# A change to a kernel

A Trainium2 kernel in raw Bass. Each change is traced through the code before it is run; then its result is given, and at the end why.

## The inputs

From the reference program:

~~~python
kernel_name = 'mk_hybrid_d1_jaxref_r8_e00b52'
~~~

The reference program's inputs, by name, type and shape:

~~~text
L0_attn_a_x: float32 [8, 512, 128]
L0_attn_a_w_qkv: float32 [3072, 128]
L0_attn_a_w_fproj: float32 [64, 32]
L0_attn_a_b_fproj: float32 [64]
L0_attn_a_w_out: float32 [128, 1024]
L0_attn_a_b_out: float32 [128]
L0_attn_b_wq: float32 [128, 128]
L0_attn_b_bq: float32 [128]
L0_attn_b_wk: float32 [128, 128]
L0_attn_b_bk: float32 [128]
L0_attn_b_wv: float32 [128, 128]
L0_attn_b_bv: float32 [128]
L0_attn_b_wo: float32 [128, 128]
L0_attn_b_bo: float32 [128]
L0_ffn_w1: float32 [512, 128]
L0_ffn_b1: float32 [512]
L0_ffn_w2: float32 [128, 512]
L0_ffn_b2: float32 [128]
~~~

## The kernel

This version passes the check below. Parts that the changes do not touch are left out, as marked.

~~~python
from contextlib import ExitStack
import numpy as np
import concourse.bass as bass
from concourse import mybir
F32 = mybir.dt.float32
F16 = mybir.dt.float16
ALU = mybir.AluOpType
ACT = mybir.ActivationFunctionType
AX = mybir.AxisListType
P = 128
BATCH, SEQ, DIM = 8, 512, 128
TOKENS = BATCH * SEQ
# ... lines 13 to 18 left out
A_HEADS, A_HEAD = 16, 64
# ... lines 20 to 24 left out
B_HEADS, B_HEAD, CHUNK = 16, 8, 128
CHUNKS = SEQ // CHUNK
B_GROUPS = B_HEADS // 4
# ... lines 28 to 30 left out
def at_least(eng, sem, value):
    if not isinstance(value, int) or value > 0:
        eng.wait_ge(sem, value)
# ... lines 34 to 36 left out
    def sb(self, name, shape, dt):
        return self.ctx.enter_context(self.nc.sbuf_tensor(f"{self.tag}_{name}", shape, dt))
    def ps(self, name, shape):
        return self.ctx.enter_context(self.nc.psum_tensor(f"{self.tag}_{name}", shape, F32))
    def sem(self, name):
        return self.ctx.enter_context(self.nc.semaphore(f"{self.tag}_{name}"))
class Norm:
# ... lines 44 to 60 left out
    def dve_moments(self, dve, n, x4):
# ... lines 62 to 66 left out
        dve.tensor_tensor(self.apart[:], st[:, :, 1], st[:, :, 4], ALU.subtract).then_inc(self.moment_steps, 1)
        dve.tensor_tensor(self.squares[:], st[:, :, 2], st[:, :, 5], ALU.add).then_inc(self.moment_steps, 1)
        dve.wait_ge(self.moment_steps, 6 * n + 3)
        dve.tensor_scalar(self.mean[:], self.mean[:], 0.5, None, ALU.mult).then_inc(self.moment_steps, 1)
        dve.scalar_tensor_tensor(out=self.apart[:], in0=self.apart[:], scalar=half / 2.0, in1=self.apart[:],
                                 op0=ALU.mult, op1=ALU.mult).then_inc(self.moment_steps, 1)
# ... lines 73 to 75 left out
        dve.tensor_scalar(self.var_eps[:], self.squares[:], 1.0 / DIM, EPS, ALU.mult,
# ... lines 77 to 80 left out
    def dve_apply(self, dve, n, x4):
        dve.wait_ge(self.rstd_ready, n + 1)
        for t in range(TPB):
            dve.tensor_scalar(self.normed[:, t, :], x4[:, t, :], self.mean[:, t:t + 1], self.rstd[:, t:t + 1],
                              ALU.subtract, ALU.mult).then_inc(self.normed_ready, 1)
# ... lines 86 to 90 left out
    def act_hi(self, act, n, hi):
        act.wait_ge(self.turned, n + 1)
        act.activation(hi, self.bank[:], ACT.Copy).then_inc(self.hi_ready, 1)
    def dve_lo(self, dve, n, hi, lo):
        dve.wait_ge(self.hi_ready, n + 1)
        dve.tensor_tensor(lo, self.bank[:], hi, ALU.subtract).then_inc(self.xt_ready, 1)
# ... lines 97 to 100 left out
def prepare(nc, d, x_all, ident, minus_half, wa, wf, wb):
    SLICE = 5 * A_INNER // BLOCKS
    with ExitStack() as ctx:
# ... lines 104 to 106 left out
        fourier = s.sb("fourier", [2 * FREQS, SEQ], F32)
# ... lines 108 to 118 left out
        tables_b = ("bias_k", "bias_q", "bias_v", "bias_o", "lower_rows", "head_rows", "mean_select", "causal",
                    "own_head")
        turn_bank = s.ps("turn_bank", [P, BLOCK])
        four_bank = s.ps("four_bank", [P, SEQ])
        alpha_bank = s.ps("alpha_bank", [P, SEQ])
# ... lines 124 to 146 left out
        def _(sp):
            for to, name in ((ident, "ident"), (b_out, "b_out_a"), (fourier, "fourier"), (w_four, "w_four"),
                             (b_four, "b_four")):
                sp.dma_start(to[:], d[name]).then_inc(consts_in, 16)
# ... lines 151 to 154 left out
            for to, name in ((wo_raw, "wo_a"), (w1_raw, "w1"), (w1t_raw, "w1t"), (w2t_raw, "w2t"), (wf["b1"], "b1"),
                             (wf["b2"], "b2")):
                sp.dma_start(to[:], d[name]).then_inc(later_in, 16)
            for name, to in raw_b.items():
                sp.dma_start(to[:], d[f"w{name}_b"]).then_inc(later_in, 16)
# ... lines 160 to 163 left out
        def _(dve):
# ... lines 165 to 181 left out
            dve.tensor_scalar(wa["four"][:, 0, :], wa["four"][:, 1, :], A_SCALE, None, ALU.mult).then_inc(done, 1)
            dve.wait_ge(later_in, LATER)
            dve.scalar_tensor_tensor(out=w2_abs[:], in0=w2t_raw[:], scalar=-1.0, in1=w2t_raw[:], op0=ALU.mult,
# ... lines 185 to 192 left out
            dve.scalar_tensor_tensor(out=wf["sign1"][:], in0=w1t_raw[:], scalar=0.0, in1=below[:, 0, :],
                                     op0=ALU.is_gt, op1=ALU.subtract).then_inc(done, 1)
            dve.scalar_tensor_tensor(out=s2_flat, in0=w2_flat, scalar=0.0, in1=below[:, 1, :],
                                     op0=ALU.is_gt, op1=ALU.subtract).then_inc(done, 1)
            dve.wait_ge(alpha1_sum, 1)
            dve.tensor_scalar(wf["alpha1"][:], wf["alpha1"][:], 1.0 / DIM, None, ALU.mult).then_inc(done, 1)
            dve.tensor_scalar(wb["bias_q"][:], wb["bias_q"][:], B_SCALE, None, ALU.mult).then_inc(done, 1)
            for n, (raw, hi, lo) in enumerate(to_split):
                dve.wait_ge(other_hi_ready, n + 1)
                dve.scalar_tensor_tensor(out=lo[:], in0=raw[:], scalar=WSCALE, in1=hi[:], op0=ALU.mult,
                                         op1=ALU.subtract).then_inc(done, 1)
# ... lines 204 to 206 left out
        def _(pool):
            def add_bias(n):
                pool.wait_ge(norm.normed_ready, TPB * n + TPB)
                x4 = x_all[:, bass.ds(n * TPB, TPB), :]
                pool.tensor_tensor(x4, x4, b_out[:].unsqueeze(1).to_broadcast([P, TPB, DIM]),
                                   ALU.add).then_inc(bias_added, 1)
            def split(n):
# ... lines 214 to 216 left out
                pool.tensor_tensor(w_lo[:, at], w_raw[:, at], w_hi[:, at], ALU.subtract).then_inc(w_split, 1)
# ... lines 218 to 227 left out
        def _(act):
# ... lines 229 to 231 left out
            for n in range(BLOCKS):
                at = slice(n * SLICE, (n + 1) * SLICE)
                norm.act_hi(act, n, wa["xt_hi"][:, n * BLOCK:(n + 1) * BLOCK])
                act.activation(w_hi[:, at], w_raw[:, at], ACT.Copy, scale=WSCALE).then_inc(w_hi_ready, 1)
                act.wait_ge(w_hi_ready, n + 1)
                act.activation(w_raw[:, at], w_raw[:, at], ACT.Copy, scale=WSCALE).then_inc(w_scaled, 1)
            act.wait_ge(four_mm, 1)
            act.activation(wa["four"][:, 1, :], four_bank[:], ACT.Identity, bias=b_four[:, 0:1]).then_inc(four_k_ready, 1)
            act.wait_ge(later_in, LATER)
            for raw, hi, _ in to_split:
                act.activation(hi[:], raw[:], ACT.Copy, scale=WSCALE).then_inc(other_hi_ready, 1)
# ... lines 243 to 253 left out
def attention_a(nc, x_all, ident, wa):
# ... lines 255 to 260 left out
    with ExitStack() as ctx:
        s = Space(nc, ctx, "ah")
        cos_part = s.sb("cos_part", [P, 2, SEQ], F32)
        sin_part = s.sb("sin_part", [P, 2, SEQ], F32)
        rot_hi = s.sb("rot_hi", [P, 2, SEQ], F16)
        rot_lo = s.sb("rot_lo", [P, 2, SEQ], F16)
        k_stack = s.sb("k_stack", [P, 2, 2, SEQ], F16)
        qh_stack = s.sb("qh_stack", [P, 2, 2, SEQ], F16)
        ql_stack = s.sb("ql_stack", [P, 2, 2, SEQ], F16)
        v_full = s.sb("v_full", [P, SEQ], F32)
# ... lines 271 to 273 left out
        probs = s.sb("probs", [P, 2, HQ, SEQ], F32)
# ... lines 275 to 278 left out
        ot_hi = s.sb("ot_hi", [P, SEQ], F16)
        ot_lo = s.sb("ot_lo", [P, SEQ], F16)
        scores = s.ps("scores", [P, 2, HQ, SEQ])
        pt = s.ps("pt", [P, TPB, HQ * P])
        pv = s.ps("pv", [P, 4, P])
        side = s.ps("side", [P, SEQ])
        scores_ready = s.sem("scores_ready")
# ... lines 286 to 343 left out
        def _(sp):
            def stack(n, par):
                for which in (0, 1):
                    sp.wait_ge(rot_split[which], n + 1)
                    if not isinstance(n, int) or n > 1:
                        sp.wait_ge(scores_ready, 4 * n - 4)
                    for h in range(2):
                        own = slice(h * A_HEAD, (h + 1) * A_HEAD)
                        for half in range(2):
                            to = slice(half * A_HEAD, (half + 1) * A_HEAD)
                            if which == 0:
                                sp.dma_start(qh_stack[to, par, h, :], rot_hi[own, 0, :]).then_inc(stacked[0], 16)
                                sp.dma_start(ql_stack[to, par, h, :], rot_lo[own, 0, :]).then_inc(stacked[0], 16)
                            else:
                                part = rot_lo if half else rot_hi
                                sp.dma_start(k_stack[to, par, h, :], part[own, 1, :]).then_inc(stacked[1], 16)
            def ahead():
                stack(0, 0)
                stack(1, 1)
            def step(g, par):
                if not is_last(g, 2):
                    stack(g + 2, par)
# ... lines 366 to 369 left out
        def _(pe):
            def project(kind, n):
                w = bass.ds(n % A_PAIRS * P, P)
                x = bass.ds(n // A_PAIRS * SEQ, SEQ)
                three_products(pe, side[:], w_hi[:, kind, w], w_lo[:, kind, w], xt_hi[:, x],
                               xt_lo[:, x]).then_inc(side_ready, 1)
            def project_v(n):
                w = bass.ds(n % A_PAIRS * P, P)
                for t in range(TPB):
                    x = bass.ds(n // A_PAIRS * SEQ + t * P, P)
                    done = three_products(pe, side[:, t * P:(t + 1) * P], xt_hi[:, x], xt_lo[:, x],
                                          w_hi[:, V, w], w_lo[:, V, w])
                done.then_inc(side_ready, 1)
            def score(g, par, u):
# ... lines 384 to 387 left out
                at_least(pe, exp_ready, HQ * (4 * g + u - 1))
                for t in range(HQ):
                    q = slice((half * HQ + t) * P, (half * HQ + t + 1) * P)
                    pe.matmul(scores[:, u % 2, t, :], qh_stack[:, par, h, q], k_stack[:, par, h, :],
                              start=True, stop=False)
                    done = pe.matmul(scores[:, u % 2, t, :], ql_stack[:, par, h, q], k_stack[:, par, h, :],
                                     start=False, stop=True)
                done.then_inc(scores_ready, 1)
            def turn(g, u):
                pe.wait_ge(exp_ready, HQ * (4 * g + u + 1))
                at_least(pe, pt_split, 4 * g + u)
# ... lines 399 to 403 left out
            def values(g, par, u):
# ... lines 405 to 408 left out
                at_least(pe, pv_taken, 4 * g + u)
# ... lines 410 to 418 left out
            def turn_out(p, par):
                pe.wait_ge(pv_taken, 4 * p + 4)
                for t in range(TPB):
                    done = pe.transpose(side[:, t * P:(t + 1) * P], heads_out[:, par, t, :], ident[:])
                done.then_inc(side_ready, 1)
            def project_out(p):
# ... lines 425 to 428 left out
                for t in range(TPB):
                    tok = slice(t * P, (t + 1) * P)
                    done = three_products(pe, side[:, tok], ot_hi[:, tok], ot_lo[:, tok], o_hi, o_lo)
# ... lines 432 to 478 left out
            def ahead():
                for n in (0, 1):
                    for which, (cos_kind, sin_kind) in enumerate(((Q, QR), (K, KR))):
                        at_least(pe, side_copied, 2 * n + which)
# ... lines 483 to 496 left out
        def _(act):
            def exps(g, u):
                act.wait_ge(max_ready, 4 * g + u + 1)
                at_least(act, pt_ready, 4 * g + u - 1)
                for t in range(HQ):
                    act.activation(probs[:, u % 2, t, :], scores[:, u % 2, t, :], ACT.Exp,
                                   bias=neg_max[:, u % 2, t:t + 1]).then_inc(exp_ready, 1)
            def probs_hi(g, u):
                act.wait_ge(pt_ready, 4 * g + u + 1)
                at_least(act, pv_ready, 4 * g + u - 1)
                act.activation(pt_hi[:, u % 2, :, :], pt[:], ACT.Copy).then_inc(pt_hi_ready, 1)
            def copy_rotated(which, n, count):
                act.wait_ge(side_ready, count + 1)
                at_least(act, rot_split[which], n)
                act.activation(sin_part[:, which, :], side[:], ACT.Copy).then_inc(side_copied, 1)
            def rotated_hi(which, n):
                act.wait_ge(rotated[which], n + 1)
                at_least(act, stacked[which], 16 * (Q_COPIES, K_COPIES)[which] * n)
                act.activation(rot_hi[:, which, :], cos_part[:, which, :], ACT.Copy).then_inc(rot_hi_ready[which], 1)
            def value_full(n, count):
                act.wait_ge(side_ready, count + 1)
                at_least(act, v_split, n)
                act.activation(v_full[:], side[:], ACT.Copy, scale=1.0 / WSCALE).then_inc(v_copied, 1)
            def value_hi(n, par):
                act.wait_ge(v_copied, n + 1)
                at_least(act, pv_ready, 4 * n - 4)
                act.activation(v_hi[:, par, :, :, 0:A_HEAD], v_full[:].rearrange("p (t h c) -> p t h c", t=TPB, h=2),
                               ACT.Copy).then_inc(v_hi_ready, 1)
            def out_hi(p, count):
                act.wait_ge(side_ready, count + 1)
                act.activation(ot_hi[:], side[:], ACT.Copy).then_inc(ot_hi_ready, 1)
# ... lines 528 to 530 left out
            def step(g, par):
                for u in range(4):
# ... lines 533 to 535 left out
                    if u == 2 and not is_last(g):
                        value_full(g + 1, side_count(g, "v"))
# ... lines 538 to 544 left out
            def ahead():
# ... lines 546 to 551 left out
                value_full(0, 8)
# ... lines 553 to 556 left out
        def _(pool):
            def rotate(which, n, cos_count):
                pool.wait_ge(side_copied, 2 * n + which + 1)
                pool.tensor_tensor(sin_part[:, which, :], sin_part[:, which, :], sin[:, which, :],
                                   ALU.mult).then_inc(sin_steps[which], 1)
# ... lines 562 to 568 left out
            def value_lo(n, par):
                pool.wait_ge(v_hi_ready, n + 1)
                pool.tensor_tensor(v_lo[:, par, :, :, :].rearrange("p t h c -> p (t h) c"),
                                   v_full[:].rearrange("p (a c) -> p a c", c=A_HEAD),
                                   v_hi[:, par, :, :, 0:A_HEAD].rearrange("p t h c -> p (t h) c"),
                                   ALU.subtract).then_inc(v_split, 1)
            def rotated_lo(which, n):
                pool.wait_ge(rot_hi_ready[which], n + 1)
                pool.tensor_tensor(rot_lo[:, which, :], cos_part[:, which, :], rot_hi[:, which, :],
                                   ALU.subtract).then_inc(rot_split[which], 1)
# ... lines 579 to 595 left out
        def _(dve):
            def maxima(g, u):
                dve.wait_ge(scores_ready, 4 * g + u + 1)
                at_least(dve, exp_ready, HQ * (4 * g + u - 1))
                dve.tensor_reduce(neg_max[:, u % 2, :], scores[:, u % 2, :, :], AX.X, ALU.max,
                                  negate=True).then_inc(max_ready, 1)
            def probs_lo(g, u):
                dve.wait_ge(pt_hi_ready, 4 * g + u + 1)
                dve.tensor_tensor(pt_lo[:, u % 2, :, :], pt[:], pt_hi[:, u % 2, :, :],
                                  ALU.subtract).then_inc(pt_split, 1)
            def normalise(g, par, u):
# ... lines 607 to 610 left out
                dve.tensor_tensor(heads_out[:, par, half * HQ:(half + 1) * HQ, h * A_HEAD:(h + 1) * A_HEAD],
                                  pv[:, 0:HQ, 0:A_HEAD],
                                  inv_sum[:, u % 2, :].unsqueeze(2).to_broadcast([P, HQ, A_HEAD]),
                                  ALU.mult).then_inc(pv_taken, 1)
            def times_cos(which, n, count):
                dve.wait_ge(side_ready, count + 1)
                at_least(dve, rot_split[which], n)
                dve.tensor_tensor(cos_part[:, which, :], side[:], cos[:, which, :], ALU.mult).then_inc(side_taken, 1)
            def out_lo(p):
                dve.wait_ge(ot_hi_ready, p + 1)
                dve.tensor_tensor(ot_lo[:], side[:], ot_hi[:], ALU.subtract).then_inc(ot_split, 1)
            def add_out(p, count, before):
# ... lines 623 to 625 left out
                dve.scalar_tensor_tensor(out=x4, in0=side[:], scalar=1.0 / WSCALE, in1=x4, op0=ALU.mult,
# ... lines 627 to 664 left out
def feed_forward(nc, x_all, ident, minus_half, w, tag):
    with ExitStack() as ctx:
# ... lines 667 to 731 left out
        def _(act):
            def activate(n, par):
                at_least(act, down_free, n)
                for j in range(HT):
                    act.wait_ge(up_ready, HT * n + j + 1)
                    act.activation(hidden[:, par, j, :], up[:, j, :], ACT.Gelu, bias=w["b1"][:, j:j + 1],
                                   scale=w["alpha1"][:, j:j + 1]).then_inc(gelu_ready, 1)
                    act.wait_ge(gelu_ready, HT * n + j + 1)
                    act.activation(hidden_hi[:, par, j, :], hidden[:, par, j, :], ACT.Copy).then_inc(hidden_hi_ready, 1)
# ... lines 741 to 750 left out
        def _(pool):
            def split(n, par):
                for j in range(HT):
                    pool.wait_ge(hidden_hi_ready, HT * n + j + 1)
                    pool.tensor_tensor(hidden_lo[:, par, j, :], hidden[:, par, j, :], hidden_hi[:, par, j, :],
                                       ALU.subtract).then_inc(hidden_split, 1)
# ... lines 757 to 766 left out
        def _(dve):
            def combine(n):
# ... lines 769 to 771 left out
                dve.tensor_tensor(scaled[:], down[:], w["alpha2"][:].unsqueeze(1).to_broadcast([P, TPB, DIM]),
                                  ALU.mult).then_inc(down_free, 1)
                dve.tensor_tensor(x4, x4, w["b2"][:].unsqueeze(1).to_broadcast([P, TPB, DIM]),
# ... lines 775 to 778 left out
            def lower(n, par):
                norm.dve_lo(dve, n, xt_hi[:, par, :], xt_lo[:, par, :])
            def step(n, par):
                if has(n + 2):
                    lower(n + 2, par)
# ... lines 784 to 791 left out
            for n in range(3):
                norm.dve_apply(dve, n, x_block(n))
                norm.dve_moments(dve, n + 1, x_block(n + 1))
                if n < 2:
                    lower(n, n)
            steps(dve, step)
def attention_b(nc, x_all, ident, minus_half, w):
    SEQS = BATCH
    UNITS = 2 * CHUNKS
    UH = B_HEADS // 2
    VC = B_HEAD + 1
    INTER = B_HEADS * CHUNKS
    SIDE = ("xt", "k0", "k1", "k2", "k3", "q0", "q1", "q2", "q3", "km", "v", "si", "vm", "ot", "op", "at", "io")
    ACT_TAKES = ("k0", "k1", "k2", "k3", "q0", "q1", "q2", "q3", "io")
    OUTPUT = ("ot", "op")
    with ExitStack() as ctx:
        s = Space(nc, ctx, "b")
        xt_hi = s.sb("xt_hi", [P, SEQ], F16)
        xt_lo = s.sb("xt_lo", [P, SEQ], F16)
# ... lines 811 to 818 stand in the diff
        km_full = s.sb("km_full", [P, B_GROUPS, CHUNKS], F32)
        km_lower = s.sb("km_lower", [P, B_GROUPS, CHUNKS], F16)
        km_stack = s.sb("km_stack", [P, B_GROUPS, CHUNKS], F16)
        km_heads = s.sb("km_heads", [P, B_GROUPS, 4, CHUNKS], F16)
        v_full = s.sb("v_full", [P, CHUNKS, DIM], F32)
        v_hi = s.sb("v_hi", [P, 2, CHUNKS, B_HEADS, VC], F16)
        v_lo = s.sb("v_lo", [P, 2, CHUNKS, B_HEADS, B_HEAD], F16)
        vm_full = s.sb("vm_full", [INTER, DIM], F32)
        vm_hi = s.sb("vm_hi", [INTER, DIM], F16)
        vm_lo = s.sb("vm_lo", [INTER, DIM], F16)
        inter = s.sb("inter", [P, CHUNKS * INTER], F32)
        inter_max = s.sb("inter_max", [P, INTER], F32)
# ... lines 831 to 834 left out
        at_hi = s.sb("at_hi", [INTER, SEQ], F16)
        at_lo = s.sb("at_lo", [INTER, SEQ], F16)
# ... lines 837 to 844 left out
        ot_hi = s.sb("ot_hi", [P, SEQ], F16)
        ot_lo = s.sb("ot_lo", [P, SEQ], F16)
# ... lines 847 to 849 left out
        side = s.ps("side", [P, SEQ])
        norm = Norm(s, ident, minus_half, side)
        side_ready = s.sem("side_ready")
        dve_took = s.sem("dve_took")
        act_took = s.sem("act_took")
        scores_ready = s.sem("scores_ready")
        max_ready = s.sem("max_ready")
        exp_ready = s.sem("exp_ready")
        pt_ready = s.sem("pt_ready")
        pt_hi_ready = s.sem("pt_hi_ready")
        pt_split = s.sem("pt_split")
        pv_ready = s.sem("pv_ready")
        inv_ready = s.sem("inv_ready")
        intra_ready = s.sem("intra_ready")
# ... lines 864 to 870 stand in the diff
        v_hi_ready = s.sem("v_hi_ready")
        v_split = s.sem("v_split")
        vm_steps = s.sem("vm_steps")
        inter_steps = s.sem("inter_steps")
        inter_exp_ready = s.sem("inter_exp_ready")
        at_hi_ready = s.sem("at_hi_ready")
        ot_hi_ready = s.sem("ot_hi_ready")
        bias_added = s.sem("bias_added")
        ones_set = s.sem("ones_set")
        def uses(n_or_b, item):
            t = n_or_b + 1 if item in OUTPUT else n_or_b
            short = [i for i in SIDE if i not in OUTPUT]
            kinds = lambda items: (len(items), sum(i not in ACT_TAKES for i in items), sum(i in ACT_TAKES for i in items))
            if not isinstance(t, int):
                before, per = kinds(SIDE[:SIDE.index(item)]), kinds(SIDE)
                ahead = kinds(short)
                t_ = n_or_b + 2 if item in OUTPUT else n_or_b
                return tuple(2 * a + p * (t_ - 2) + x for a, p, x in zip(ahead, per, before))
            t_ = n_or_b + 2 if item in OUTPUT else n_or_b
            if t_ < 2:
                done = short * t_ + short[:short.index(item)]
            elif t_ < SEQS:
                done = short * 2 + list(SIDE) * (t_ - 2) + list(SIDE[:SIDE.index(item)])
            else:
                done = short * 2 + list(SIDE) * (SEQS - 2) + list(OUTPUT) * (t_ - SEQS) + list(OUTPUT[:OUTPUT.index(item)])
            return kinds(done)
        def all_of(n_or_b, item):
            return uses(n_or_b, item)[0]
# ... lines 899 to 911 left out
        def unit_after(b, u, ahead):
            return b + (u + ahead) // UNITS, (u + ahead) % UNITS
# ... lines 914 to 919 left out
        def _(pe):
            def bank_free(n, item):
                _, by_dve, by_act = uses(n, item)
                at_least(pe, dve_took, by_dve)
                at_least(pe, act_took, by_act)
            def turn_x(n):
                bank_free(n, "xt")
                pe.wait_ge(norm.normed_ready, TPB * n + TPB)
                for t in range(TPB):
                    mm = pe.transpose(side[:, t * P:(t + 1) * P], norm.normed[:, t, :], ident[:])
                mm.then_inc(side_ready, 1)
            def project(name, g, n):
                bank_free(n, f"{name}{g}")
                rows = slice(g * P, (g + 1) * P)
                three_products(pe, side[:], w[f"{name}_hi"][:, rows], w[f"{name}_lo"][:, rows], xt_hi[:],
                               xt_lo[:]).then_inc(side_ready, 1)
            def key_means(n):
                bank_free(n, "km")
                pe.wait_ge(xm_split, 2 * n + 2)
                for g in range(B_GROUPS):
                    rows = slice(g * P, (g + 1) * P)
                    mm = three_products(pe, side[:, g * CHUNKS:(g + 1) * CHUNKS], w["k_hi"][:, rows],
                                        w["k_lo"][:, rows], xm_hi[:], xm_lo[:])
                mm.then_inc(side_ready, 1)
            def project_v(n):
                bank_free(n, "v")
                for c in range(CHUNKS):
                    tok = slice(c * P, (c + 1) * P)
                    mm = three_products(pe, side[:, tok], xt_hi[:, tok], xt_lo[:, tok], w["v_hi"][:], w["v_lo"][:])
                mm.then_inc(side_ready, 1)
            def inter_scores(n, par):
                bank_free(n, "si")
                pe.wait_ge(stack_ready, 8 * n + 8)
                pe.wait_ge(km_steps, 6 * n + 6)
                for c in range(CHUNKS):
                    for g in range(B_GROUPS):
                        at = (c * B_GROUPS + g) * 16
                        mm = pe.matmul(side[:, at:at + 16], q_stack[:, par, g, c * P:(c + 1) * P],
                                       km_heads[:, g, :, :], start=True, stop=True)
                mm.then_inc(side_ready, 1)
            def value_means(n, par):
                bank_free(n, "vm")
                pe.wait_ge(v_split, n + 1)
                for c in range(CHUNKS):
                    pe.matmul(side[0:INTER, 0:DIM], w["mean_select"][:, c, :], v_hi[:, par, c, :, 0:B_HEAD],
                              start=(c == 0), stop=False)
                    mm = pe.matmul(side[0:INTER, 0:DIM], w["mean_select"][:, c, :], v_lo[:, par, c, :, :],
                                   start=False, stop=(c == CHUNKS - 1))
                mm.then_inc(side_ready, 1)
            def turn_inter(n):
# ... lines 970 to 972 left out
                for c in range(CHUNKS):
                    mm = pe.transpose(side[:, c * P:(c + 1) * P],
                                      inter_probs[:, c:c + 2, :].rearrange("p c i -> p (c i)"), ident[:])
                mm.then_inc(side_ready, 1)
            def inter_product(n):
                bank_free(n, "io")
                pe.wait_ge(vm_steps, 2 * n + 2)
                for c in range(CHUNKS):
                    tok = slice(c * P, (c + 1) * P)
                    mm = three_products(pe, side[:, tok], at_hi[:, tok], at_lo[:, tok], vm_hi[:], vm_lo[:])
                mm.then_inc(side_ready, 1)
            def turn_out(p, par):
                bank_free(p, "ot")
                pe.wait_ge(out_ready, UNITS * p + UNITS)
                for c in range(CHUNKS):
                    mm = pe.transpose(side[:, c * P:(c + 1) * P], heads_out[:, par, c, :], ident[:])
                mm.then_inc(side_ready, 1)
            def project_out(p):
                bank_free(p, "op")
                for c in range(CHUNKS):
                    tok = slice(c * P, (c + 1) * P)
                    mm = three_products(pe, side[:, tok], ot_hi[:, tok], ot_lo[:, tok], w["o_hi"][:], w["o_lo"][:])
                mm.then_inc(side_ready, 1)
            def score(b, par, u):
                c, half = u // 2, u % 2
                if u == 0:
                    pe.wait_ge(stack_ready, 8 * b + 8)
                    pe.wait_ge(k_heads_ready, 4 * b + 4)
                at_least(pe, exp_ready, UH * (UNITS * b + u - 1))
                for j in range(2):
                    g = 2 * half + j
                    mm = pe.matmul(scores[:, u % 2, 4 * j:4 * j + 4, :], q_stack[:, par, g, c * P:(c + 1) * P],
                                   k_heads[:, par, g, :, c * P:(c + 1) * P], start=True, stop=True)
                mm.then_inc(scores_ready, 1)
            def turn(b, u):
                pe.wait_ge(exp_ready, UH * (UNITS * b + u + 1))
                at_least(pe, pt_split, UNITS * b + u)
# ... lines 1010 to 1012 left out
            def values(b, par, u):
# ... lines 1014 to 1016 left out
                pe.wait_ge(pt_split, UNITS * b + u + 1)
                at_least(pe, intra_ready, UNITS * b + u)
# ... lines 1019 to 1025 left out
            def step(b, par):
                nxt = 1 - par
                none = lambda: None
                first_of = (lambda: turn_x(b + 1), lambda: project("k", 1, b + 1), lambda: project("k", 3, b + 1),
                            lambda: project("q", 1, b + 1), lambda: project("q", 3, b + 1),
                            lambda: project_v(b + 1), lambda: value_means(b + 1, nxt), none)
                second_of = (lambda: project("k", 0, b + 1), lambda: project("k", 2, b + 1),
                             lambda: project("q", 0, b + 1), lambda: project("q", 2, b + 1),
                             lambda: key_means(b + 1), lambda: inter_scores(b + 1, nxt), none,
                             lambda: turn_inter(b + 1))
                for u in range(UNITS):
# ... lines 1037 to 1042 left out
                    if not (is_last(b) and u >= UNITS - 2):
                        score(b2, par if u < UNITS - 2 else nxt, u2)
                    if not is_last(b):
                        second_of[u]()
                    if u == 6 and not is_first(b):
                        turn_out(b - 1, nxt)
                    if u > 0:
                        values(b, par, u - 1)
                    elif not is_first(b):
                        values(b - 1, nxt, UNITS - 1)
                if not is_last(b):
                    inter_product(b + 1)
            def ahead():
                turn_x(0)
                for name in ("k", "q"):
                    for g in range(B_GROUPS):
# ... lines 1059 to 1066 left out
                score(0, 0, 1)
            def tail():
                values(SEQS - 1, 1, UNITS - 1)
                turn_out(SEQS - 1, 1)
                project_out(SEQS - 1)
            run(pe, ahead, step, tail)
        @block.scalar
        def _(act):
            def x_hi(n):
                act.wait_ge(side_ready, all_of(n, "xt") + 1)
                act.activation(xt_hi[:], side[:], ACT.Copy).then_inc(norm.hi_ready, 1)
# ... lines 1078 to 1089 stand in the diff
            def inter_hi(n):
                act.wait_ge(side_ready, all_of(n, "at") + 1)
                act.activation(at_hi[:], side[0:INTER, :], ACT.Copy).then_inc(at_hi_ready, 1)
            def inter_copy(n, par):
                act.wait_ge(side_ready, all_of(n, "io") + 1)
                act.activation(inter_out[:, par, :, :].rearrange("p c f -> p (c f)"), side[:],
                               ACT.Copy).then_inc(act_took, 1)
            def out_hi(p):
                act.wait_ge(side_ready, all_of(p, "ot") + 1)
                act.activation(ot_hi[:], side[:], ACT.Copy).then_inc(ot_hi_ready, 1)
            def value_hi(n, par):
                act.wait_ge(dve_took, uses(n, "v")[1] + 1)
                at_least(act, pv_ready, UNITS * (n - 1))
                act.activation(v_hi[:, par, :, :, 0:B_HEAD],
                               v_full[:].rearrange("p c (h e) -> p c h e", h=B_HEADS),
                               ACT.Copy).then_inc(v_hi_ready, 1)
            def exps(b, u):
                act.wait_ge(max_ready, UNITS * b + u + 1)
                at_least(act, pt_ready, UNITS * b + u - 1)
                for h in range(UH):
                    act.activation(probs[:, u % 2, h, :], scores[:, u % 2, h, :], ACT.Exp,
                                   bias=neg_max[:, u % 2, h:h + 1]).then_inc(exp_ready, 1)
            def probs_hi(b, u):
                act.wait_ge(pt_ready, UNITS * b + u + 1)
                at_least(act, pv_ready, UNITS * b + u - 1)
                act.activation(pt_hi[:, u % 2, :, :], pt[:], ACT.Copy).then_inc(pt_hi_ready, 1)
            def step(b, par):
                nxt = 1 - par
                n = b + 1
                none = lambda: None
                early = (lambda: x_hi(n), lambda: biased("k", 1, n), lambda: biased("k", 3, n),
                         lambda: biased("q", 1, n), lambda: biased("q", 3, n), none, none, none)
                late = (lambda: biased("k", 0, n), lambda: biased("k", 2, n), lambda: biased("q", 0, n),
                        lambda: biased("q", 2, n), none, lambda: value_hi(n, nxt), lambda: inter_exps(n),
                        lambda: inter_hi(n))
                for u in range(UNITS):
                    probs_hi(b, u)
                    if not is_last(b):
                        early[u]()
                    if not (is_last(b) and u == UNITS - 1):
                        exps(*unit_after(b, u, 1))
                    if not is_last(b):
                        late[u]()
                    if u == 6 and not is_first(b):
                        out_hi(b - 1)
                if not is_last(b):
                    inter_copy(n, nxt)
            def ahead():
                act.wait_ge(ones_set, 1)
                x_hi(0)
                for name in ("k", "q"):
                    for g in range(B_GROUPS):
                        biased(name, g, 0)
                value_hi(0, 0)
                inter_exps(0)
                inter_hi(0)
                inter_copy(0, 0)
                exps(0, 0)
            run(act, ahead, step, lambda: out_hi(SEQS - 1))
        @block.gpsimd
        def _(pool):
            def add_bias(n):
                pool.wait_ge(norm.normed_ready, TPB * n + TPB)
# ... lines 1153 to 1185 stand in the diff
            def x_lo_and_sums(n):
                dve.wait_ge(norm.hi_ready, n + 1)
                dve.tensor_tensor(xt_lo[:], side[:], xt_hi[:], ALU.subtract).then_inc(norm.xt_ready, 1)
                dve.tensor_reduce(xm[:], side[:].rearrange("p (c t) -> p c t", c=CHUNKS), AX.X,
                                  ALU.add).then_inc(dve_took, 1)
            def x_means(n):
                dve.wait_ge(dve_took, uses(n, "xt")[1] + 1)
                dve.tensor_scalar(xm_hi[:], xm[:], 1.0 / CHUNK, None, ALU.mult).then_inc(xm_split, 1)
# ... lines 1194 to 1204 stand in the diff
                dve.wait_ge(side_ready, all_of(n, "km") + 1)
                flat = lambda t: t[:].rearrange("p g c -> p (g c)")
                dve.scalar_tensor_tensor(out=km_full[:], in0=side[:, 0:B_GROUPS * CHUNKS].rearrange(
                    "p (g c) -> p g c", g=B_GROUPS), scalar=1.0 / WSCALE,
                    in1=w["bias_k"][:].unsqueeze(2).to_broadcast([P, B_GROUPS, CHUNKS]), op0=ALU.mult,
                    op1=ALU.add).then_inc(dve_took, 1)
                dve.wait_ge(dve_took, uses(n, "km")[1] + 1)
                dve.tensor_scalar(flat(km_lower), flat(km_full), w["lower_rows"][:, 0:1], None,
                                  ALU.mult).then_inc(km_steps, 1)
                dve.wait_ge(km_steps, 6 * n + 1)
                dve.tensor_tensor(flat(km_stack), flat(km_full), flat(km_lower), ALU.subtract).then_inc(km_steps, 1)
                dve.wait_ge(km_steps, 6 * n + 2)
                for r in range(4):
                    dve.tensor_scalar(km_heads[:, :, r, :], km_stack[:], w["head_rows"][:, r:r + 1], None,
                                      ALU.mult).then_inc(km_steps, 1)
            def value_full(n):
                dve.wait_ge(side_ready, all_of(n, "v") + 1)
                if not is_first(n):
                    dve.wait_ge(v_split, n)
                dve.scalar_tensor_tensor(out=v_full[:], in0=side[:].rearrange("p (c f) -> p c f", c=CHUNKS),
                                         scalar=1.0 / WSCALE,
                                         in1=w["bias_v"][:].unsqueeze(1).to_broadcast([P, CHUNKS, DIM]),
                                         op0=ALU.mult, op1=ALU.add).then_inc(dve_took, 1)
            def value_lo(n, par):
                dve.wait_ge(v_hi_ready, n + 1)
                dve.tensor_tensor(v_lo[:, par, :, :, :].rearrange("p c h e -> p (c h) e"),
                                  v_full[:].rearrange("p c (h e) -> p (c h) e", h=B_HEADS),
                                  v_hi[:, par, :, :, 0:B_HEAD].rearrange("p c h e -> p (c h) e"),
                                  ALU.subtract).then_inc(v_split, 1)
            def inter_shift(n):
# ... lines 1235 to 1238 left out
                dve.tensor_tensor(inter[:], side[:, 0:CHUNKS * INTER], w["causal"][:], ALU.add).then_inc(dve_took, 1)
                dve.wait_ge(dve_took, uses(n, "si")[1] + 1)
                dve.tensor_reduce(inter_max[:], quads(inter), AX.X, ALU.max).then_inc(inter_steps, 1)
                dve.wait_ge(inter_steps, 5 * n + 1)
                dve.tensor_tensor(quads(inter), quads(inter),
                                  inter_max[:].unsqueeze(2).to_broadcast([P, INTER, CHUNKS]),
                                  ALU.subtract).then_inc(inter_steps, 1)
            def inter_normalise(n):
# ... lines 1247 to 1252 left out
                dve.tensor_tensor(inter_probs[:, 0:CHUNKS, :].rearrange("p c (i j) -> p (c i) j", j=CHUNKS), quads(inter_exp),
                                  inter_inv[:].unsqueeze(2).to_broadcast([P, INTER, CHUNKS]),
                                  ALU.mult).then_inc(inter_steps, 1)
            def means_of_v(n):
                dve.wait_ge(side_ready, all_of(n, "vm") + 1)
                if not is_first(n):
                    dve.wait_ge(act_took, uses(n - 1, "io")[2] + 1)
                dve.tensor_tensor(vm_full[:], side[0:INTER, 0:DIM], w["own_head"][:], ALU.mult).then_inc(dve_took, 1)
                dve.wait_ge(dve_took, uses(n, "vm")[1] + 1)
                dve.tensor_copy(vm_hi[:], vm_full[:]).then_inc(vm_steps, 1)
                dve.wait_ge(vm_steps, 2 * n + 1)
                dve.tensor_tensor(vm_lo[:], vm_full[:], vm_hi[:], ALU.subtract).then_inc(vm_steps, 1)
            def inter_lo(n):
                dve.wait_ge(at_hi_ready, n + 1)
                dve.tensor_tensor(at_lo[:], side[0:INTER, :], at_hi[:], ALU.subtract).then_inc(dve_took, 1)
            def out_lo(p):
                dve.wait_ge(ot_hi_ready, p + 1)
                dve.tensor_tensor(ot_lo[:], side[:], ot_hi[:], ALU.subtract).then_inc(dve_took, 1)
            def add_out(p):
# ... lines 1272 to 1274 left out
                dve.scalar_tensor_tensor(out=x4, in0=side[:].rearrange("p (t f) -> p t f", t=TPB),
                                         scalar=1.0 / WSCALE, in1=x4, op0=ALU.mult, op1=ALU.add).then_inc(dve_took, 1)
            def maxima(b, u):
                dve.wait_ge(scores_ready, UNITS * b + u + 1)
                at_least(dve, exp_ready, UH * (UNITS * b + u - 1))
                dve.tensor_reduce(neg_max[:, u % 2, :], scores[:, u % 2, :, :], AX.X, ALU.max,
                                  negate=True).then_inc(max_ready, 1)
            def probs_lo(b, u):
                dve.wait_ge(pt_hi_ready, UNITS * b + u + 1)
                dve.tensor_tensor(pt_lo[:, u % 2, :, :], pt[:], pt_hi[:, u % 2, :, :],
                                  ALU.subtract).then_inc(pt_split, 1)
            def normalise(b, par, u):
                c, half = u // 2, u % 2
                dve.wait_ge(pv_ready, UNITS * b + u + 1)
                dve.reciprocal(inv_sum[:], pv[:, :, B_HEAD]).then_inc(inv_ready, 1)
                dve.wait_ge(inv_ready, UNITS * b + u + 1)
                dve.tensor_tensor(intra_out[:], pv[:, :, 0:B_HEAD], inv_sum[:].unsqueeze(2).to_broadcast([P, UH, B_HEAD]),
                                  ALU.mult).then_inc(intra_ready, 1)
                dve.wait_ge(intra_ready, UNITS * b + u + 1)
                if u == 0:
                    dve.wait_ge(act_took, uses(b, "io")[2] + 1)
                cols = slice(half * UH * B_HEAD, (half + 1) * UH * B_HEAD)
                dve.tensor_tensor(heads_out[:, par, c, cols], intra_out[:].rearrange("p h e -> p (h e)"),
                                  inter_out[:, par, c, cols], ALU.add).then_inc(out_ready, 1)
# ... lines 1299 to 1306 stand in the diff
                    if u == 7 and not is_first(b):
                        out_lo(b - 1)
                    if u == 0 and not is_last(b):
                        x_lo_and_sums(n)
                    probs_lo(b, u)
                    if u == 0 and not is_last(b):
                        x_means(n)
                    if not is_last(b):
                        early[u]()
                    b2, u2 = unit_after(b, u, 2)
                    if not (is_last(b) and u >= UNITS - 2):
                        maxima(b2, u2)
                    if u == 7 and not is_first(b):
                        add_out(b - 1)
                    if not is_last(b):
                        late[u]()
                    if u > 0:
                        normalise(b, par, u - 1)
                    elif not is_first(b):
                        normalise(b - 1, nxt, UNITS - 1)
                    if not (isinstance(b, int) and b >= SEQS - 2):
                        if u == 1:
                            norm.dve_moments(dve, b + 2, x_block(b + 2))
                        if u == 4:
                            norm.dve_apply(dve, b + 2, x_block(b + 2))
            def ahead():
                dve.memset(v_hi[:], 1.0).then_inc(ones_set, 1)
                dve.memset(inter_probs[:, CHUNKS, :], 0.0).then_inc(ones_set, 1)
                norm.dve_moments(dve, 0, x_block(0))
                norm.dve_apply(dve, 0, x_block(0))
# ... lines 1337 to 1344 stand in the diff
                inter_shift(0)
                means_of_v(0)
                inter_normalise(0)
                inter_lo(0)
                maxima(0, 0)
                maxima(0, 1)
            def tail():
                normalise(SEQS - 1, 1, UNITS - 1)
                out_lo(SEQS - 1)
                add_out(SEQS - 1)
            run(dve, ahead, step, tail)
def program(nc, d, out):
    with ExitStack() as ctx:
# ... lines 1358 to 1365 left out
        wb = {"k_hi": s.sb("k_hi", [P, HIDDEN], F16), "k_lo": s.sb("k_lo", [P, HIDDEN], F16),
# ... lines 1367 to 1369 left out
              "bias_k": s.sb("bias_k", [P, B_GROUPS], F32), "bias_q": s.sb("bias_q", [P, B_GROUPS], F32),
              "bias_v": s.sb("bias_v", [P, DIM], F32), "bias_o": s.sb("bias_o", [P, DIM], F32),
              "lower_rows": s.sb("lower_rows", [P, 2], F32), "head_rows": s.sb("head_rows", [P, 4], F32),
# ... lines 1373 to 1375 left out
        with ExitStack() as keep:
            a = Space(nc, keep, "aw")
            wa = {"xt_hi": a.sb("xt_hi", [P, TOKENS], F16), "xt_lo": a.sb("xt_lo", [P, TOKENS], F16),
                  "w_hi": a.sb("w_hi", [P, 5, A_INNER], F16), "w_lo": a.sb("w_lo", [P, 5, A_INNER], F16),
                  "wo_hi": a.sb("wo_hi", [P, A_PAIRS, DIM], F16), "wo_lo": a.sb("wo_lo", [P, A_PAIRS, DIM], F16),
                  "cos": a.sb("cos", [P, 2, SEQ], F32), "sin": a.sb("sin", [P, 2, SEQ], F32),
                  "four": a.sb("four", [P, 2, SEQ], F32)}
# ... lines 1383 to 1393 left out
def layouts(a):
# ... lines 1395 to 1400 left out
    d["w_a"] = np.stack([w.reshape(A_INNER, DIM).T for w in kinds], axis=1)
# ... lines 1402 to 1405 left out
    pos = np.arange(SEQ, dtype=np.float32)[:, None]
# ... lines 1407 to 1423 left out
    def stacked(t):
        t = t.reshape(B_GROUPS, 4, 1, B_HEAD, -1)
        return np.concatenate([t, t, t, np.zeros_like(t)], axis=2).reshape(HIDDEN, -1)
    for name in "qk":
        d[f"w{name}_b"] = stacked(f[f"attn_b_w{name}"]).T
        d[f"bias_{name}"] = stacked(f[f"attn_b_b{name}"]).reshape(B_GROUPS, P).T
    for name in "vo":
        d[f"w{name}_b"] = f[f"attn_b_w{name}"].T
        d[f"bias_{name}"] = np.broadcast_to(f[f"attn_b_b{name}"], (P, DIM))
    row = np.arange(P)
    copy = row % 32 // B_HEAD
    d["lower_rows"] = np.stack([copy == 1, copy == 2], axis=1).astype(np.float32)
# ... lines 1436 to 1443 left out
def kernel(**inputs):
# ... lines 1445 to 1454 left out
    return np.ascontiguousarray(got.transpose(1, 0, 2)).reshape(BATCH, SEQ, DIM)
~~~

## The check

Each version is built for the chip and then run in the instruction-level simulator with its race detector on. The run must end, and the outputs must be finite and agree with the reference within bounds. A version can fail by a data race, a semaphore race, a deadlock, NaN or inf, wrong values, a read of memory that it has not written, or a refusal by the build. The simulator fills memory that was never written with NaN and refuses most reads of bytes that still belong to an earlier tile. The race detector takes semaphore waits and drains, with what follows from them, as order. Queue order serves between TensorE's matmuls and transposes, except in the row-tile case below; on another engine it does not order a compute instruction's write after an earlier compute instruction's read, whatever the distance. It also counts as data races, when nothing orders them, two engines on one PSUM bank and 32-partition quadrant, reads included; two matmuls from different row tiles of one tiling mode into one bank and quadrant; and two Pool instructions in which different Q7 cores both read or both write the same 16 partitions, the cores being counted from each operand's start partition. A wait on an engine's compute instruction covers its earlier compute instructions. Most reads of SBUF or PSUM bytes last written under another tensor's name are refused, padding included.

## Change 1, to the kernel above

~~~diff
--- before.py
+++ after.py
@@ -811,8 +811,8 @@
         xm = s.sb("xm", [P, CHUNKS], F32)
         xm_hi = s.sb("xm_hi", [P, CHUNKS], F16)
         xm_lo = s.sb("xm_lo", [P, CHUNKS], F16)
-        full = s.sb("full", [P, 2, SEQ], F32)
-        lower = s.sb("lower", [P, 2, SEQ], F16)
+        full = s.sb("full", [P, B_GROUPS, SEQ], F32)
+        lower = s.sb("lower", [P, B_GROUPS, SEQ], F16)
         q_stack = s.sb("q_stack", [P, 2, B_GROUPS, SEQ], F16)
         k_stack = s.sb("k_stack", [P, B_GROUPS, SEQ], F16)
         k_heads = s.sb("k_heads", [P, 2, B_GROUPS, 4, SEQ], F16)
@@ -864,7 +864,8 @@
         out_ready = s.sem("out_ready")
         xm_sum = s.sem("xm_sum")
         xm_split = s.sem("xm_split")
-        lower_ready = s.sem("lower_ready")
+        k_lower_ready = s.sem("k_lower_ready")
+        q_lower_ready = s.sem("q_lower_ready")
         stack_ready = s.sem("stack_ready")
         k_heads_ready = s.sem("k_heads_ready")
         km_steps = s.sem("km_steps")
@@ -1078,12 +1079,9 @@
             def biased(name, g, n):
                 i = g + (0 if name == "k" else B_GROUPS)
                 act.wait_ge(side_ready, all_of(n, f"{name}{g}") + 1)
-                at_least(act, stack_ready, 8 * n + i - 1)
-                act.activation(full[:, i % 2, :], side[:], ACT.Identity, bias=w[f"bias_{name}"][:, g:g + 1],
+                at_least(act, stack_ready, 8 * n + i - 3)
+                act.activation(full[:, g, :], side[:], ACT.Identity, bias=w[f"bias_{name}"][:, g:g + 1],
                                scale=(1.0 if name == "k" else B_SCALE) / WSCALE).then_inc(act_took, 1)
-                act.wait_ge(act_took, uses(n, f"{name}{g}")[2] + 1)
-                rows = w["lower_rows"][:, (0 if name == "k" else 1):(1 if name == "k" else 2)]
-                act.activation(lower[:, i % 2, :], full[:, i % 2, :], ACT.Copy, scale=rows).then_inc(lower_ready, 1)
             def inter_exps(n):
                 act.wait_ge(inter_steps, 5 * n + 2)
                 act.activation(inter_exp[:], inter[:], ACT.Exp).then_inc(inter_exp_ready, 1)
@@ -1153,33 +1151,36 @@
                 x4 = x_block(n)
                 pool.tensor_tensor(x4, x4, w["bias_o"][:].unsqueeze(1).to_broadcast([P, TPB, DIM]),
                                    ALU.add).then_inc(bias_added, 1)
-            def stack(name, g, n, par):
-                i = g + (0 if name == "k" else B_GROUPS)
-                pool.wait_ge(lower_ready, 8 * n + i + 1)
-                if name == "k":
-                    at_least(pool, k_heads_ready, 4 * n)
-                    to = k_stack[:, g, :]
-                else:
-                    at_least(pool, scores_ready, UNITS * (n - 1))
-                    to = q_stack[:, par, g, :]
-                pool.tensor_tensor(to, full[:, i % 2, :], lower[:, i % 2, :], ALU.subtract).then_inc(stack_ready, 1)
+            def stack_k(g, n):
+                pool.wait_ge(k_lower_ready, B_GROUPS * n + g + 1)
+                at_least(pool, k_heads_ready, 4 * n)
+                pool.tensor_tensor(k_stack[:, g, :], full[:, g, :], lower[:, g, :], ALU.subtract).then_inc(stack_ready, 1)
+            def stack_q(g, n, par):
+                pool.wait_ge(act_took, uses(n, f"q{g}")[2] + 1)
+                pool.tensor_tensor(lower[:, g, :], full[:, g, :], w["lower_rows"][:, 1:2].to_broadcast([P, SEQ]),
+                                   ALU.mult).then_inc(q_lower_ready, 1)
+                pool.wait_ge(q_lower_ready, B_GROUPS * n + g + 1)
+                at_least(pool, scores_ready, UNITS * (n - 1))
+                pool.tensor_tensor(q_stack[:, par, g, :], full[:, g, :], lower[:, g, :],
+                                   ALU.subtract).then_inc(stack_ready, 1)
             def step(b, par):
                 n = b + 1
                 if not is_last(b):
                     add_bias(n)
                     for g in range(B_GROUPS):
-                        stack("k", g, n, 1 - par)
+                        stack_k(g, n)
                     if not (isinstance(b, int) and b >= SEQS - 2):
                         norm.pool_rstd(pool, b + 2)
                     for g in range(B_GROUPS):
-                        stack("q", g, n, 1 - par)
+                        stack_q(g, n, 1 - par)
             def ahead():
                 norm.pool_rstd(pool, 0)
                 add_bias(0)
-                for name in ("k", "q"):
-                    for g in range(B_GROUPS):
-                        stack(name, g, 0, 0)
                 norm.pool_rstd(pool, 1)
+                for g in range(B_GROUPS):
+                    stack_k(g, 0)
+                for g in range(B_GROUPS):
+                    stack_q(g, 0, 0)
             run(pool, ahead, step, lambda: None)
         @block.vector
         def _(dve):
@@ -1194,11 +1195,15 @@
                 dve.wait_ge(xm_split, 2 * n + 1)
                 dve.scalar_tensor_tensor(out=xm_lo[:], in0=xm[:], scalar=1.0 / CHUNK, in1=xm_hi[:], op0=ALU.mult,
                                          op1=ALU.subtract).then_inc(xm_split, 1)
-            def heads_of_k(n, par):
+            def lower_k(g, n):
+                dve.wait_ge(act_took, uses(n, f"k{g}")[2] + 1)
+                dve.tensor_scalar(lower[:, g, :], full[:, g, :], w["lower_rows"][:, 0:1], None,
+                                  ALU.mult).then_inc(k_lower_ready, 1)
+            def heads_of_k(n, par, heads):
                 dve.wait_ge(stack_ready, 8 * n + B_GROUPS)
                 if not is_first(n):
                     at_least(dve, scores_ready, UNITS * (n - 1))
-                for r in range(4):
+                for r in heads:
                     dve.tensor_scalar(k_heads[:, par, :, r, :], k_stack[:], w["head_rows"][:, r:r + 1], None,
                                       ALU.mult).then_inc(k_heads_ready, 1)
             def means_of_k(n):
@@ -1299,8 +1304,10 @@
             def step(b, par):
                 nxt, n = 1 - par, b + 1
                 none = lambda: None
-                early = (none, none, none, none, lambda: heads_of_k(n, nxt), lambda: value_full(n), none, none)
-                late = (none, none, none, none, lambda: means_of_k(n),
+                early = (none, lambda: lower_k(0, n), lambda: lower_k(2, n), none, none, lambda: value_full(n), none,
+                         none)
+                late = (none, lambda: lower_k(1, n), lambda: lower_k(3, n), lambda: heads_of_k(n, nxt, (0, 1, 2)),
+                        lambda: (means_of_k(n), heads_of_k(n, nxt, (3,))),
                         lambda: (value_lo(n, nxt), inter_shift(n)), lambda: means_of_v(n),
                         lambda: (inter_normalise(n), inter_lo(n)))
                 for u in range(UNITS):
@@ -1337,8 +1344,10 @@
                 x_lo_and_sums(0)
                 x_means(0)
                 norm.dve_moments(dve, 1, x_block(1))
+                for g in range(B_GROUPS):
+                    lower_k(g, 0)
                 norm.dve_apply(dve, 1, x_block(1))
-                heads_of_k(0, 0)
+                heads_of_k(0, 0, range(4))
                 means_of_k(0)
                 value_full(0)
                 value_lo(0, 0)
~~~

### Trace

1. Hunks, in the diff's order.
 - `full` and `lower` grow from 2 to `B_GROUPS` = 4 slots.
 - `lower_ready` gives way to `k_lower_ready` and `q_lower_ready`.
 - `biased` writes `full[:, g, :]`, waits `stack_ready` at `8 * n + i - 3`, and loses its second activation and the self-wait on `act_took`.
 - Pool: `stack` becomes `stack_k` and `stack_q`; the latter multiplies `lower` itself. In `ahead`, `pool_rstd(1)` moves before the stacks.
 - DVE: new `lower_k`; `heads_of_k` takes a list of heads.
 - DVE `step`: the `early` and `late` tables place `lower_k` at u = 1 and 2, heads 0 to 2 at u = 3, head 3 at u = 4.
 - DVE `ahead`: four `lower_k` calls precede `dve_apply(1)`.

2. Space. `full` adds 2·512·4 = 4096 bytes and `lower` 2·512·2 = 2048 bytes a partition. The total cannot be formed from the printed lines; the growth is 6 KiB. The large printed tensors of this stage (`k_heads` 32 KiB, `q_stack` 8, `full` 8, `lower` 4, `k_stack` 4 and smaller ones) leave ample room against the roughly 208 KiB usable that the Trainium skill gives on its SBUF page.

3. Counts of `act_took`. ACT increments it for k0..k3, q0..q3 and io, nine a sequence, in that order: u0 late k0; u1 k1, k2; u2 k3, q0; u3 q1, q2; u4 q3. `uses(n, "k0")[2] + 1` is 1 for n = 0, 10 for n = 1, and 2·9 + 0 + 1 = 19 for n = 2, where every item is counted. q3 at n = 1 is 17. One engine makes all these increments, so no other increment can meet the wait. The symbolic branch gives 18 + 9(t−2) + x, which agrees for t ≥ 2.

4. Can ACT overwrite `full[:, g]` too early? `stack_ready` counts k0..k3 as 1..4 and q0..q3 as 5..8 within a sequence. For n = 1, k0 waits at 5, which is `stack_q(0, 0)`; k3 waits at 8, `stack_q(3, 0)`. For n = 1, q0 (i = 4) waits at 9, `stack_k(0, 1)`; q3 waits at 12. For n = 7, k0 waits at 53 = 8·6 + 5. The awaited instruction is the slot's last Pool reader each time, and a wait on it covers the earlier Pool multiply. DVE's read in `lower_k` precedes `stack_k`, which waited on `k_lower_ready`. Closed by the `- 3`.

5. Who orders `lower[:, g]`? DVE writes it after the `act_took` count of biased k g, which itself waited for `stack_q(g, n-1)`; the write therefore follows the former Pool read. `stack_k` reads after `k_lower_ready` at `4n + g + 1`. The multiply in `stack_q` writes the same slot that `stack_k` on Pool read before, and Pool queue order does not order a write after a read. The line `pool.wait_ge(act_took, uses(n, f"q{g}")[2] + 1)` does: that ACT instruction waited for `stack_ready` 8n + g + 1, the completion of `stack_k(g, n)`. The subtract reads `lower` behind `q_lower_ready` at 4n + g + 1, so the read after a write is held too. All four accesses are chained.

6. Is `full` visible to `stack_k`, which no longer waits on ACT? Its wait on `k_lower_ready` follows from DVE's, which waited on `act_took`. The order is transitive and the slot is not rewritten before `stack_ready`.

7. Does splitting the heads expose `k_stack` or `k_heads`? `stack_k(g, n)` waits `k_heads_ready` at 4n, all four heads of n−1, head 3 included. `heads_of_k` waits 8n + 4 in both calls. It waits `scores_ready` at 8(n−1) before overwriting the parity last read by sequence n−2's scores. PE's `score` with u = 0 waits 4b + 4; heads still run in order 0, 1, 2, 3. Covered.

8. Operands. `lower_k` is a DVE `tensor_scalar` with a [P, 1] fp32 scalar and F16 output, as `km_lower` has. `stack_q` multiplies fp32 by `w["lower_rows"][:, 1:2].to_broadcast([P, SEQ])`, a step-0 view of a loaded table, in SBUF; no PSUM operand reaches GpSimd, which the Trainium skill's PSUM page forbids. Column 0 serves k and column 1 serves q, as the removed `rows` chose. The product with a 0/1 mask rounds to F16 as the removed ACT copy did, so the values agree.

9. Deadlock in the start. Pool: rstd(0), bias(0), rstd(1), then stacks. DVE: moments(1), `lower_k` 0..3, `dve_apply(1)`. `lower_k(3, 0)` needs biased k3, whose bound 8·0 + 3 − 3 = 0 is skipped, and PE's projection, which needs `xt_lo` and the k2 eviction. Neither needs Pool's stacks. rstd(1) needs moments(1), issued earlier on DVE. q0 waits `stack_ready` 1, which needs `lower_k(0, 0)`. Then heads wait 4. No cycle.

10. Deadlock in a middle step, n = b + 1.
 - u1: DVE `lower_k(0)` needs k0 from ACT u0 late; `lower_k(1)` needs k1 from ACT u1 early, which follows `probs_hi(b, 1)` and needs PE's k1. `maxima(b, 3)` needs `score` 3, issued after PE's k1, which needs only k0 evicted.
 - u2: ACT k3, then q0 waits 8n + 1, `stack_k(0)`, fed by DVE u1. DVE's `lower_k(3)` needs k3, before q0. PE's `values(b, 1)` follows q0's projection, which waits for k3's eviction only.
 - u3: q1 waits 8n + 2 and q2 8n + 3, fed by u1 and u2. Heads wait 8n + 4, fed by `lower_k(3)` in u2.
 - u4: q3 waits 8n + 4; key means wait q3's eviction; DVE's `means_of_k` follows, then head 3.
 - Pool's rstd(b + 2) between the stacks needs moments(b + 2), issued by DVE at the end of u1, and its result is used at u4.
 PE's score for the next sequence at u6 needs head 3 from u4 and `stack_ready` 8n + 8, both available. b = 6 gives n = 7 without rstd; b = 7 skips the work.

11. Neighbours. `means_of_k` now runs before head 3, but keeps its own waits on `side_ready` and `dve_took`. The removed ACT self-wait guarded only the removed read of `full`. Left-out lines of `Norm` and PE's `step` start are not altered by the diff.

12. No fault was found. The riskiest access is Pool's new write of `lower[:, g, :]` behind `stack_k`'s read, and the `act_took` wait closes it through `8 * n + i - 3`. The forecast is a pass, with small doubt over the left-out lines.

Verdict before the run: it passes the check (chance of passing: 91 in 100).

### Result

The version passed the check.

## Why change 1 passed

A near version deadlocked:

~~~text
DeadlockException: Deadlock detected!
simulate(): machine quiescent with 36 timeline(s) still parked — deadlock:
  core 0 I-3990: parked on SemWait { wait: SyncWait { sync_type: semaphore, id: 179, ant_name: Some("b_act_took"), wait_mode: sem_ge_imm, wait_value: Some(5), wait_reg: None }, receive_overhead_ns: 29 }
  core 0 I-6978: parked on SemWait { wait: SyncWait { sync_type: semaphore, id: 194, ant_name: Some("b_stack_ready"), wait_mode: sem_ge_imm, wait_value: Some(1), wait_reg: None }, receive_overhead_ns: 8 }
[cut]
~~~

From that version to this one:

~~~diff
--- before.py
+++ after.py
@@ -1177,9 +1177,9 @@
                 norm.pool_rstd(pool, 0)
                 add_bias(0)
+                norm.pool_rstd(pool, 1)
                 for g in range(B_GROUPS):
                     stack_k(g, 0)
                 for g in range(B_GROUPS):
                     stack_q(g, 0, 0)
-                norm.pool_rstd(pool, 1)
             run(pool, ahead, step, lambda: None)
         @block.vector
@@ -1345,7 +1345,7 @@
                 x_means(0)
                 norm.dve_moments(dve, 1, x_block(1))
-                norm.dve_apply(dve, 1, x_block(1))
                 for g in range(B_GROUPS):
                     lower_k(g, 0)
+                norm.dve_apply(dve, 1, x_block(1))
                 heads_of_k(0, 0, range(4))
                 means_of_k(0)
~~~

The likeliest place to break was the start-up order of Pool and DVE. In the near version DVE issued `norm.dve_apply(dve, 1, x_block(1))` before the `lower_k(g, 0)` loop. Its `dve.wait_ge(self.rstd_ready, n + 1)` needs 2, which `norm.pool_rstd(pool, 1)` presumably supplies (its body is left out). Pool issued that call after all stacks, and `stack_k(0, 0)` waits `k_lower_ready` 1 from `lower_k(0, 0)`, stuck behind the apply: a closed cycle.

The printed part of the message shows the fallout, not the cycle's two waits. I-6978, `b_stack_ready` at 1, fits ACT's `biased("q", 0, 0)`: 8·0 + 4 − 3 = 1. I-3990, `b_act_took` at 5, is likely PE's `bank_free` for q1: four k evictions and q0's make 5.

Here Pool's rstd(1) precedes the stacks and DVE's `lower_k` precedes the apply. By the code either move alone opens the cycle; not run separately. The Trainium skill's PSUM page calls the VectorE and GpSimdE queues strict FIFO, so each stops at its first unmet wait.

The slots also hold: `8 * n + i - 3` makes ACT await the slot's last stack, and Pool's `act_took` wait in `stack_q` carries that order to its rewrite of `lower`.

The trace in hindsight. Step 9 decided it: it places "rstd(1)" before the stacks and the `lower_k` calls before `dve_apply(1)`, the two orders that the near version lacked. Recounted: `act_took` 10 for k0 at n = 1, 17 for q3, 19 at n = 2; `stack_ready` 5, 8, 9, 12 and 53 in step 4. Step 12 named the `lower` rewrite as the riskiest access, while the near run broke on the start order. Steps 9 and 10 lean on left-out lines: the body of `pool_rstd`, and PE's `first_of` calls in `step`. The pass settles in the build and the simulator the start-up, the space in step 2 and the broadcast operand in step 8; it says nothing about a run on the chip.

To carry over. When work moves between engines, write out each engine's prologue in issue order and check that no wait depends, through another queue, on an instruction placed behind that same wait.
